# A change to a kernel

A Trainium2 kernel in raw Bass. Each change is traced through the code before it is run; then its result is given, and at the end why.

## The inputs

From the reference program:

~~~python
kernel_name = 'mk_gnn_resnorm_d1_gnn_r8_cb563f'
_drawn_inputs = setup_inputs
def setup_inputs(seed: int=0):
    np.random.seed(seed)
    _w = jnp.asarray
    def _rec_inputs():
        import jax
        import jax.numpy as jnp
        _gk = jax.random.key(seed)
        x = -0.0008691 + 1 * jax.random.normal(jax.random.fold_in(_gk, 1), (12500, 128), jnp.float32)
        _s = jax.random.randint(jax.random.fold_in(_gk, 2), (100000,), 0, 12500, jnp.int32)
        _d = jax.random.randint(jax.random.fold_in(_gk, 3), (100000,), 0, 12500, jnp.int32)
        _loop = jnp.arange(12500, dtype=jnp.int32)
        src = jnp.concatenate([_s, _d, _loop])
        dst = jnp.concatenate([_d, _s, _loop])
        _o = jnp.argsort(dst, stable=True)
        src = src[_o]
        dst = dst[_o]
        return (x, src, dst)
    x, src, dst = _rec_inputs()
    def _L0_gnn_setup():
        import jax, jax.numpy as jnp
        import numpy as np
        N_NODES = 1250
        N_EDGES = 80000
        D_IN = 128
        D_OUT = 128
        key = jax.random.key(seed)
        ks = jax.random.split(key, 8)
        x = jax.random.normal(ks[0], (N_NODES, D_IN), dtype=jnp.float32)
        edge_index = jax.random.randint(ks[1], (2, N_EDGES), 0, N_NODES, dtype=jnp.int64)
        batch = jnp.zeros((N_NODES,), dtype=jnp.int64)
        s_in = 1.0 / np.sqrt(D_IN)
        s_out = 1.0 / np.sqrt(D_OUT)
        W_lin = jax.random.uniform(ks[2], (D_OUT, D_IN), jnp.float32, -s_in, s_in)
        b_lin = jax.random.uniform(ks[3], (D_OUT,), jnp.float32, -s_in, s_in)
        W_gate = jax.random.uniform(ks[4], (1, D_IN), jnp.float32, -s_in, s_in)
        b_gate = jax.random.uniform(ks[5], (1,), jnp.float32, -s_in, s_in)
        W_out = jax.random.uniform(ks[6], (D_OUT, D_OUT), jnp.float32, -s_out, s_out)
        b_out = jax.random.uniform(ks[7], (D_OUT,), jnp.float32, -s_out, s_out)
        return {'x': x, 'edge_index': edge_index, 'batch': batch, 'W_lin': W_lin, 'b_lin': b_lin, 'W_gate': W_gate, 'b_gate': b_gate, 'W_out': W_out, 'b_out': b_out}
    _L0_gnn_all = _L0_gnn_setup()
    _L0_gnn_in = {k: v for k, v in _L0_gnn_all.items() if k in ('W_lin', 'b_lin', 'W_gate', 'b_gate', 'W_out', 'b_out')}
    del _L0_gnn_all
    return {'x': x, 'src': src, 'dst': dst, 'L0_gnn_W_lin': _L0_gnn_in['W_lin'], 'L0_gnn_b_lin': _L0_gnn_in['b_lin'], 'L0_gnn_W_gate': _L0_gnn_in['W_gate'], 'L0_gnn_b_gate': _L0_gnn_in['b_gate'], 'L0_gnn_W_out': _L0_gnn_in['W_out'], 'L0_gnn_b_out': _L0_gnn_in['b_out']}
def setup_inputs(seed=0):
    import zlib
    import numpy as np
    out = dict(_drawn_inputs(seed))
    spreads = {}
    factors = {}
    for name, (base, spread) in spreads.items():
        noise = np.random.default_rng([zlib.crc32(name.encode()), seed]).standard_normal(out[name].shape)
        drawn = base * np.exp(spread * noise) if base else spread * noise
        out[name] = jnp.asarray(drawn.astype(out[name].dtype))
    for name, factor in factors.items():
        out[name] = (out[name] * factor).astype(out[name].dtype)
    return out
~~~

## The kernel

This version passes the check below. Parts that the changes do not touch are left out, as marked.

~~~python
import numpy as np
import concourse.bass as bass
from concourse import mybir
from contextlib import ExitStack
F32 = mybir.dt.float32
BF16 = mybir.dt.bfloat16
I32 = mybir.dt.int32
ALU = mybir.AluOpType
ACT = mybir.ActivationFunctionType
AX = mybir.AxisListType
ENGINE = mybir.EngineType
P = 128
NODES, FEAT, EDGES = 12500, 128, 212500
BLOCKS = -(-NODES // P)
LAST_ROWS = NODES - (BLOCKS - 1) * P
DST_BITS, ROW_BITS, PLACE_BITS = 14, 14, 7
KEY_BASE = 0x40000000
DST_MASK, ROW_MASK, PLACE_MASK, BLOCK_MASK = (1 << DST_BITS) - 1, (1 << ROW_BITS) - 1, P - 1, 127
LAST_KEY = KEY_BASE | (BLOCKS * P - 1) << DST_BITS
LOG_COLS, LOG_ROWS = 8, 7
BIG = 7
LOG_BIG = LOG_COLS + LOG_ROWS
LOG_KEYS = LOG_BIG + 3
BCOLS = 1 << LOG_COLS
COLS = BIG * BCOLS
KEYS = P * COLS
HALF = COLS // 2
BANK = 512
PARTS = [(0, 4), (4, 7)]
LAG = 2
MAIN_COLS = 1656
REST_ROWS, REST_COLS = 14, 38
KEY_COLS = MAIN_COLS + REST_COLS
TAIL_ROWS = 16
T = 40
TILES = -(-EDGES // P)
CHUNKS = -(-TILES // T)
SLOTS = TILES + BLOCKS - 1
ROUNDS = -(-SLOTS // T)
RING = 5
WINDOW = 4
BATCH = 4
NB = T // BATCH
WIDTH = FEAT + 1
ROW = FEAT + 2
NODE_ROWS, NODE_COLS = 125, 100
TURN = 3
X_PARTS = 4
BATCHES = [(at, min(TURN, NODE_COLS - at)) for at in range(0, NODE_COLS, TURN)]
NEG = -1.0e30
FAR = 1.0e6
GB = 7
GROUPS = BLOCKS // GB
Z = 4
def check_shapes():
    assert P * MAIN_COLS + REST_ROWS * REST_COLS == EDGES and NODE_ROWS * NODE_COLS == NODES and EDGES < KEYS and EDGES % P
    assert CHUNKS * T * P < KEYS and (WINDOW - 1) * T >= BLOCKS - 1 and NODES < BLOCKS * P
    assert RING == WINDOW + 1 and SLOTS - 1 <= TILES - 1 + BLOCKS - 1
    assert KEY_COLS <= COLS and PARTS[1][0] * BCOLS <= MAIN_COLS and HALF == GB * FEAT and GB == 7
    assert BLOCKS % GB == 0 and GROUPS % 2 == 0
def tiles_of(c):
    return min(T, TILES - c * T)
def batches_of(n):
    return -(-min(T, SLOTS - n * T) // BATCH)
def last_use(c):
    slot = min(c * T + T - 1 + BLOCKS - 1, SLOTS - 1)
    return sum(batches_of(n) for n in range(slot // T)) + (slot % T) // BATCH + 1
def batches_upto(n):
    return sum(batches_of(m) for m in range(n))
def slots_upto(n):
    return batches_upto(n) * BATCH
def as_float(bits):
    return float(np.array([bits], np.uint32).view(np.float32)[0])
def graph_attention(nc, x, src, dst, w_lin, b_lin, w_gate, b_gate, w_out, b_out, out):
    check_shapes()
    with ExitStack() as ctx:
        def sb(name, shape, dt=F32):
            return ctx.enter_context(nc.sbuf_tensor(name, shape, dt))
        def sem(name):
            return ctx.enter_context(nc.semaphore(name))
        table = nc.dram_tensor("node_table", (NODES, ROW), F32).ap()
        skeys = nc.dram_tensor("sorted_keys", (1 + KEYS + TAIL_ROWS * P,), I32).ap()
# ... lines 83 to 89 left out
        ring = sb("ring", [P, RING * T * ROW])
# ... lines 91 to 93 left out
        early_at = NODE_COLS * ROW
        def early_sb(width, rows=P):
            start = early_at + sum(early.values())
            early[start] = width
            assert start + width <= RING * T * ROW
            return ring[0:rows, start:start + width]
        nodes_t = [early_sb(TURN * NODE_ROWS) for k in range(2)]
        bg = sb("bg", [1, 1])
        iota_i, iota_row = sb("iota_i", [P, P], I32), sb("iota_row", [P, P])
        part_idx_i, part_idx = sb("part_idx_i", [P, 1], I32), sb("part_idx", [P, 1])
        ident = sb("ident", [P, P])
        ones = sb("ones", [P, P])
# ... lines 106 to 113 left out
        zero_key = sb("zero_key", [1, 1], I32)
        eps_col = sb("eps_col", [P, 1])
        k3 = [sb(f"k3_{k}", [T, 3, P], I32) for k in range(2)]
        node_i, node_f = sb("node_i", [T, 3, P], I32), sb("node_f", [T, 3, P])
        dst_r, row_r = sb("dst_r", [T, P], I32), sb("row_r", [T, P], I32)
        prev_place_i, block_i = sb("prev_place_i", [T, 1], I32), sb("block_i", [T, 1], I32)
        dst_f, row_f, block_f = sb("dst_f", [T, P]), sb("row_f", [T, P]), sb("block_f", [T, 1])
        prev_place = [sb(f"prev_place{k}", [T, 1]) for k in range(2)]
        ends = sb("ends", [T, WINDOW])
        ended = sb("ended", [T, WINDOW, T])
        slot_rows = sb("slot_rows", [P, T])
        slot_cols = sb("slot_cols", [1, T])
        base_rows = sb("base_rows", [P, T])
        base_cols = sb("base_cols", [1, T])
        place, wraps = sb("place", [1, T]), sb("wraps", [1, T])
        dve_at = [sb(f"dve_at{k}", [1, T, 2], I32) for k in range(2)]
        pe_at = [sb(f"pe_at{k}", [1, T], I32) for k in range(2)]
        differs = sb("differs", [T, 2, P])
        pen = [sb(f"pen{k}", [T, 2, P]) for k in range(2)]
        pen_tile = [sb(f"pen_tile{k}", [T, P]) for k in range(2)]
        goes_on = [sb(f"goes_on{k}", [T, 1]) for k in range(2)]
        gather_at = [sb(f"gather_at{k}", [P, T], I32) for k in range(2)]
        rows_t = sb("rows_t", [P, RING * T])
        drops = sb("drops", [P, RING * T])
        tile_pen = [sb(f"tile_pen{k}", [1, T]) for k in range(2)]
        run_max, run_max2, seg_max = sb("run_max", [T, P]), sb("run_max2", [T, P]), sb("seg_max", [T, P])
        carry = sb("carry", [1, T + 1])
        carry_col = sb("carry_col", [T, 1])
        drop = sb("drop", [T, 1])
        expo = sb("expo", [T, 2, P])
        weights = [sb(f"weights{k}", [P, T]) for k in range(2)]
        spread = sb("spread", [P, 2 * BATCH, P])
        def group_in(buf, at):
            return buf[:, at:at + GB * FEAT].rearrange("p (c f) -> p c f", f=FEAT)
        in_ring = T * ROW // (GB * FEAT)
# ... lines 149 to 159 left out
        bank = [ctx.enter_context(nc.psum_tensor(f"bank{k}", [P, 512], F32)) for k in range(8)]
        gate_rows = bank[4][0:T, 0:P]
        tile_pen_ps, tile_max_ps = bank[6][0:1, 384:384 + T], bank[5][0:1, 128:128 + T]
        ended_ps = bank[5][:, 256:256 + T]
        carry_ps = bank[5][0:T, 192:193]
        prep_ps = bank[6][:, 0:2 * T].rearrange("p (a t) -> p a t", a=2)
        expo_ps = bank[7][:, 0:2 * T].rearrange("p (a t) -> p a t", a=2)
        def tile_ps(slot):
            return bank[slot // 2][:, (slot % 2) * 256:(slot % 2) * 256 + WIDTH]
        src_loaded, dst_loaded, x_loaded, weights_loaded = sem("src_loaded"), sem("dst_loaded"), [sem(f"x_loaded{q}") for q in range(X_PARTS)], sem("weights_loaded")
# ... lines 170 to 175 left out
        part_stored = [sem(f"part_stored{g}") for g in range(2)]
        sums_blank = sem("sums_blank")
        ends_ready, ended_summed, slots_placed = sem("ends_ready"), sem("ended_summed"), sem("slots_placed")
        k3_loaded = [sem(f"k3_loaded{k}") for k in range(2)]
        k3_used = sem("k3_used")
        prep_done, prep_turned, prep_copied = sem("prep_done"), sem("prep_turned"), sem("prep_copied")
        rows_gathered = [sem(f"rows_gathered{k}") for k in range(RING)]
        gates_turned, run_max_done, tile_max_turned, carry_done, carry_turned = (
            sem("gates_turned"), sem("run_max_done"), sem("tile_max_turned"), sem("carry_done"), sem("carry_turned"))
        expo_done, expo_turned, weights_ready, rows_weighed = sem("expo_done"), sem("expo_turned"), sem("weights_ready"), sem("rows_weighed")
        spread_done, tiles_summed, sums_added = sem("spread_done"), sem("tiles_summed"), sem("sums_added")
# ... lines 187 to 200 left out
        def cols_of(g):
            return slice(PARTS[g][0] * BCOLS, PARTS[g][1] * BCOLS)
        def banks_of(k, back, g):
            lo, hi = PARTS[g][0] * BCOLS, PARTS[g][1] * BCOLS
            for n in range(2):
                at = lo + n * BANK
                yield bank[4 * back + 2 * g + n], at, min(BANK, hi - at), 4 * (k - LOG_COLS - 1) + 2 * back + n + 1
        def loop(engine, start, end):
            return nc.Fori(start, end, engines=[engine], hint_back_edge=True)
        block = ctx.enter_context(nc.Block())
# ... lines 211 to 217 left out
        def _(sp):
# ... lines 219 to 230 left out
            sp.dma_start(skeys[0:1].rearrange("(a n) -> a n", a=1), zero_key[:, :]).then_inc(keys_stored, 16)
            sp.dma_start(skeys[1 + KEYS:].rearrange("(p n) -> p n", n=P), iota_i[0:TAIL_ROWS, :]).then_inc(keys_stored, 16)
            def load_x(g):
                x_set = x_in[set_of[g]]
# ... lines 235 to 239 left out
            def store_keys(g):
                sp.wait_ge(steps_done[g], all_steps)
                lo, hi = PARTS[g]
                sp.dma_start(skeys[1 + lo * P * BCOLS:1 + hi * P * BCOLS].rearrange("(b p c) -> p b c", p=P, c=BCOLS),
                             rows_a.ap().bitcast(I32)[:, cols_of(g)].rearrange("p (b c) -> p b c", c=BCOLS)).then_inc(part_stored[g], 16)
            def load_chunk(c):
                for shift in range(3):
                    sp.dma_start(k3[c % 2][:, shift, :],
                                 skeys[c * T * P + shift:(c + 1) * T * P + shift].rearrange("(t n) -> t n", n=P)).then_inc(k3_loaded[c % 2], 16)
# ... lines 249 to 271 left out
        def _(pool):
            pool.iota(iota_i[:, :], [[1, P]], base=0, channel_multiplier=0)
            pool.iota(part_idx_i[:, :], [[1, 1]], base=0, channel_multiplier=1)
            pool.drain().then_inc(iotas_ready, 1)
            pool.memset(node_rows[:, :, 0:1], 1.0).then_inc(ones_ready, 1)
            pool.wait_ge(table_stored, 16)
            pool.memset(sums, 0.0).then_inc(sums_blank, 1)
            for c in range(CHUNKS):
                pool.wait_ge(prep_copied, c + 1)
                if c >= RING:
                    pool.wait_ge(tiles_summed, last_use(c - RING))
                for t in range(tiles_of(c)):
                    pool.indirect_dma_start(out=chunk_rows[c % RING][:, t, :], out_offset=None, in_=table[:, :],
                                            in_offset=bass.IndirectOffsetOnAxis(ap=gather_at[c % 2][:, t:t + 1], axis=0)
                                            ).then_inc(rows_gathered[c % RING], 16)
            pool.wait_ge(weights_loaded, 16 * 6)
            for g in range(GROUPS):
                pool.wait_ge(x_in[set_of[g]], 16 * (set_of.count(set_of[g]) + (set_of[g] == 2)))
                pool.tensor_tensor(x_at[g], x_at[g], out_bias[:, :].unsqueeze(1).to_broadcast([P, GB, FEAT]), ALU.add).then_inc(x_biased, 1)
            pool.wait_ge(dens_ready, 1)
            for g in range(GROUPS):
                if g >= Z:
                    pool.wait_ge(out_ready, g - Z + 1)
                here = sums[:, g * GB * WIDTH:(g + 1) * GB * WIDTH].rearrange("p (c w) -> p c w", w=WIDTH)
                pool.tensor_tensor(mixed[g % Z], here[:, :, 1:WIDTH],
                                   inv_den[:, g * GB:(g + 1) * GB].unsqueeze(2).to_broadcast([P, GB, FEAT]),
                                   ALU.mult).then_inc(pooled_ready, 1)
                pool.wait_ge(pooled_ready, g + 1)
                pool.wait_ge(x_biased, g + 1)
                pool.tensor_tensor(mixed[g % Z], mixed[g % Z], x_at[g], ALU.add).then_inc(resid_ready, 1)
        @block.scalar
        def _(act):
# ... lines 304 to 309 left out
            act.wait_ge(wo_turned, 1)
            act.activation(wo_t[:, :], bank[4][:, 0:P], ACT.Copy).then_inc(wo_copied, 1)
            act.wait_ge(wc_ready, 1)
            act.activation(wcg[:, 0:FEAT], bank[5][:, 0:P], ACT.Copy).then_inc(wc_copied, 1)
            for c in range(TURN):
                act.activation(row_bias[:, c, 0:FEAT], bank[5][0:1, P:2 * P], ACT.Copy)
# ... lines 316 to 318 left out
            def copy_nodes(b):
                at, n = BATCHES[b]
                act.wait_ge(nodes_turned, b + 1)
                if b >= 2:
                    act.wait_ge(nodes_mixed, b - 1)
                act.activation(nodes_t[b % 2][:, 0:n * NODE_ROWS], bank[b % 2][:, 0:n * NODE_ROWS], ACT.Copy).then_inc(nodes_copied, 1)
            def keep_rows(b):
                at, n = BATCHES[b]
                act.wait_ge(nodes_mixed, b + 1)
                act.activation(node_rows[:, at:at + n, 1:ROW],
                               bank[2 + b % 2][0:NODE_ROWS, 0:n * WIDTH].rearrange("p (n f) -> p n f", f=WIDTH), ACT.Copy).then_inc(rows_kept, 1)
            copy_nodes(0)
            for b in range(len(BATCHES)):
# ... lines 332 to 334 left out
            for k, back, g, _ in turning:
                into = rows_a if back else turn_a
                for ps, at, n, filled in banks_of(k, back, g):
                    act.wait_ge(turned[g], filled)
                    act.activation(into[:, at:at + n], ps[:, 0:n], ACT.Copy).then_inc(turn_copied[g], 1)
            def copy_prep(c):
                act.wait_ge(prep_turned, c + 1)
                act.activation(gather_at[c % 2][:, :], prep_ps[:, 0, :], ACT.Copy)
                act.activation(rows_t[:, c % RING * T:c % RING * T + T], prep_ps[:, 1, :], ACT.Copy)
                act.activation(tile_pen[c % 2][:, :], tile_pen_ps, ACT.Copy)
                act.drain().then_inc(prep_copied, 1)
            def weigh(c):
                act.wait_ge(expo_turned, c + 1)
                act.activation(drops[:, c % RING * T:c % RING * T + T], expo_ps[:, 1, :], ACT.Exp)
                act.activation(weights[c % 2][:, :], expo_ps[:, 0, :], ACT.Exp)
                act.drain().then_inc(weights_ready, 1)
                act.wait_ge(weights_ready, c + 1)
                for t in range(-(-tiles_of(c) // BATCH) * BATCH):
                    row = chunk_rows[c % RING][:, t, 0:WIDTH]
                    last = act.activation(row, row, ACT.Copy, scale=weights[c % 2][:, t:t + 1])
                    if t % BATCH == BATCH - 1:
                        last.then_inc(rows_weighed, 1)
            copy_prep(0)
            for c in range(CHUNKS):
                if c + 1 < CHUNKS:
                    copy_prep(c + 1)
                weigh(c)
            act.activation(warm[:, :], eps_col[:, :], ACT.Sqrt)
            def take_root(g):
                act.wait_ge(var_ready, g + 1)
                act.activation(std[g % 2][:, :], mean_var[g % 2][:, :, 1], ACT.Sqrt, bias=eps_col[:, 0:1]).then_inc(std_ready, 1)
# ... lines 366 to 377 left out
        def _(pe):
            pe.wait_ge(weights_loaded, 16 * 6)
            pe.wait_ge(consts_ready, 1)
            pe.nop(nofuse=True)
            pe.transpose(bank[4][:, 0:P], wo_sb[:, :], ident[:, :]).then_inc(wo_turned, 1)
            pe.wait_ge(wo_copied, 1)
            pe.matmul(bank[5][:, 0:P], lhsT=wl_sb[:, :], rhs=wo_t[:, :], start=True, stop=True)
            pe.matmul(bank[5][0:1, P:2 * P], lhsT=bl_col[:, :], rhs=wo_t[:, :], start=True, stop=True).then_inc(wc_ready, 1)
            def turn_nodes(b):
                at, n = BATCHES[b]
# ... lines 388 to 392 left out
                for c in range(n):
                    last = pe.transpose(bank[b % 2][:, c * NODE_ROWS:(c + 1) * NODE_ROWS], node_x[:, at + c, :],
                                        ident[0:NODE_ROWS, 0:NODE_ROWS])
                last.then_inc(nodes_turned, 1)
            def mix_nodes(b):
                at, n = BATCHES[b]
# ... lines 399 to 403 left out
                for c in range(n):
                    last = pe.matmul(bank[2 + b % 2][0:NODE_ROWS, c * WIDTH:(c + 1) * WIDTH],
                                     lhsT=nodes_t[b % 2][:, c * NODE_ROWS:(c + 1) * NODE_ROWS], rhs=wcg[:, :], start=False, stop=c == n - 1)
                last.then_inc(nodes_mixed, 1)
            pe.wait_ge(wc_copied, 1)
            turn_nodes(0)
# ... lines 410 to 414 left out
            for k, back, g, steps in turning:
# ... lines 416 to 420 left out
                for ps, at, n, _ in banks_of(k, back, g):
                    for q in range(0, n, P):
                        last = pe.transpose(ps[:, q:q + P], from_[:, at + q:at + q + P], ident[:, :])
                    last.then_inc(turned[g], 1)
            def turn_prep(n):
                if n < CHUNKS:
                    pe.wait_ge(prep_done, n + 1)
                    if n > 0:
                        pe.wait_ge(prep_copied, n)
                    pe.nop(nofuse=True)
                    pe.transpose(prep_ps[:, 0, :], dst_f[:, :], ident[0:T, 0:T])
                    pe.transpose(prep_ps[:, 1, :], row_f[:, :], ident[0:T, 0:T])
                    pe.transpose(tile_pen_ps, pen_tile[n % 2][:, P - 1:P], ident[0:T, 0:T]).then_inc(prep_turned, 1)
                pe.wait_ge(ends_ready, n + 1)
                if n > 0:
                    pe.wait_ge(slots_placed, n)
                pe.nop(nofuse=True)
                for k in range(WINDOW):
                    last = pe.matmul(ended_ps, lhsT=ones[0:T, :], rhs=ended[:, k, :], start=k == 0, stop=k == WINDOW - 1)
                last.then_inc(ended_summed, 1)
            def turn_softmax(c):
                pe.wait_ge(rows_gathered[c % RING], 16 * sum(tiles_of(d) for d in range(c % RING, c + 1, RING)))
                pe.nop(nofuse=True)
                pe.transpose(gate_rows, chunk_rows[c % RING][:, :, ROW - 1], ident[:, :]).then_inc(gates_turned, 1)
                pe.wait_ge(run_max_done, c + 1)
                pe.nop(nofuse=True)
                pe.transpose(tile_max_ps, run_max[:, P - 1:P], ident[0:T, 0:T]).then_inc(tile_max_turned, 1)
                pe.wait_ge(carry_done, c + 1)
                pe.nop(nofuse=True)
                pe.transpose(carry_ps, carry[0:1, 0:T], ident[0:1, 0:1]).then_inc(carry_turned, 1)
                pe.wait_ge(expo_done, c + 1)
                pe.nop(nofuse=True)
                pe.transpose(expo_ps[:, 0, :], expo[:, 0, :], ident[0:T, 0:T])
                pe.transpose(expo_ps[:, 1, :], expo[:, 1, :], ident[0:T, 0:T]).then_inc(expo_turned, 1)
            def weighed_for(n, b):
                whole = sum(-(-tiles_of(c) // BATCH) for c in range(min(n, CHUNKS)))
                return whole + (min(b + 1, -(-tiles_of(n) // BATCH)) if n < CHUNKS else 0)
            def sum_slots(n):
                pe.wait_ge(slots_placed, n + 1)
                for b in range(batches_of(n)):
                    pe.wait_ge(spread_done, batches_upto(n) + b + 1)
                    pe.wait_ge(rows_weighed, weighed_for(n, b))
                    pe.wait_ge(sums_added, slots_upto(n) + (b + 1) * BATCH)
                    if b % 2 == 0:
                        pe.nop(nofuse=True)
                        many = min(2, batches_of(n) - b) * BATCH
                        got = nc.values_load_multi_w_load_instructions(
                            pe_at[n % 2][0:1, b * BATCH:b * BATCH + many], engines=[mybir.EngineType.PE], min_val=0,
                            max_val=(RING * T - 1) * ROW, skip_runtime_bounds_check_because="a tile's place in the ring")[1]
                    for u in range(BATCH):
                        slot = (b % 2) * BATCH + u
                        last = pe.matmul(tile_ps(slot), lhsT=spread[:, slot, :], rhs=ring[:, bass.ds(got[slot], WIDTH)],
                                         start=True, stop=True)
                    last.then_inc(tiles_summed, 1)
            turn_prep(0)
            for n in range(ROUNDS):
                if n + 1 < ROUNDS:
                    turn_prep(n + 1)
                if n < CHUNKS:
                    turn_softmax(n)
                sum_slots(n)
        @block.vector
        def _(dve):
            dve.memset(zero_key[:, :], 0).then_inc(zero_ready, 1)
# ... lines 485 to 492 left out
            dve.drain()
            dve.tensor_scalar(ident[:, :], iota_row[:, :], part_idx[:, 0:1], None, ALU.is_equal)
            dve.memset(ends[:, :], -FAR)
            dve.tensor_scalar(base_rows[:, :], iota_row[:, 0:T], float((WINDOW - 1) * T), float(P), ALU.add, ALU.mult)
            dve.tensor_scalar(base_cols[:, :], iota_row[0:1, 0:T], float((WINDOW - 1) * T), float(WIDTH), ALU.add, ALU.mult)
            for k in range(LOG_ROWS):
                dve.tensor_scalar(bit_i[:, k + 1:k + 2], part_idx_i[:, :], k, 1, ALU.logical_shift_right, ALU.bitwise_and)
# ... lines 500 to 511 left out
            def prepare(c):
                k3c, par = k3[c % 2], c % 2
                dve.wait_ge(k3_loaded[par], 48 * (c // 2 + 1))
                own = k3c[:, 1, :]
                dve.tensor_scalar(node_i[:, :, :], k3c[:, :, :], DST_BITS, None, ALU.logical_shift_right)
                dve.tensor_scalar(dst_r[:, :], own, DST_MASK, None, ALU.bitwise_and)
                dve.tensor_scalar(row_r[:, :], own, DST_BITS, ROW_MASK, ALU.logical_shift_right, ALU.bitwise_and)
                dve.tensor_scalar(prev_place_i[:, :], k3c[:, 0, 0:1], DST_BITS, PLACE_MASK, ALU.logical_shift_right, ALU.bitwise_and)
                dve.tensor_scalar(block_i[:, :], k3c[:, 1, P - 1:P], DST_BITS + PLACE_BITS, BLOCK_MASK, ALU.logical_shift_right, ALU.bitwise_and)
                dve.drain().then_inc(k3_used, 1)
                if c > 0:
                    dve.wait_ge(prep_turned, c)
                dve.tensor_copy(node_f[:, :, :], node_i[:, :, :])
                dve.tensor_copy(dst_f[:, :], dst_r[:, :])
                dve.tensor_copy(row_f[:, :], row_r[:, :])
                dve.tensor_copy(prev_place[par][:, :], prev_place_i[:, :])
                dve.tensor_copy(block_f[:, :], block_i[:, :])
                dve.drain()
                dve.tensor_scalar(pen_tile[par][:, :], node_f[:, 1, :], node_f[:, 0, 0:1], NEG, ALU.not_equal, ALU.mult)
                dve.tensor_tensor(differs[:, :, :], node_f[:, 1:2, :].to_broadcast([T, 2, P]), node_f[:, 0:3:2, :], ALU.not_equal)
                dve.tensor_scalar(ends[:, c % WINDOW:c % WINDOW + 1], block_f[:, :], part_idx[0:T, 0:1], float(c * T), ALU.add, ALU.add)
                dve.drain()
                dve.tensor_scalar(pen[par][:, :, :], differs[:, :, :], NEG, None, ALU.mult)
                dve.tensor_scalar(goes_on[par][:, :], pen_tile[par][:, 0:1], 0.0, None, ALU.is_equal)
                dve.drain().then_inc(prep_done, 1)
            def find_ended(n):
                if n >= CHUNKS:
                    dve.memset(ends[:, n % WINDOW:n % WINDOW + 1], FAR)
                    dve.drain()
                if n > 0:
                    dve.wait_ge(ended_summed, n)
                dve.scalar_tensor_tensor(ended[:, :, :], ends[:, :].unsqueeze(2).to_broadcast([T, WINDOW, T]), float(-n * T),
                                         iota_row[0:T, 0:T].unsqueeze(1).to_broadcast([T, WINDOW, T]), ALU.add, ALU.is_lt).then_inc(ends_ready, 1)
            def place_slots(n):
                first = (n - (WINDOW - 1)) % RING * T
                dve.wait_ge(ended_summed, n + 1)
                at = ended_ps
                dve.scalar_tensor_tensor(slot_rows[:, :], at, float(-P), base_rows[:, :], ALU.mult, ALU.add)
                dve.scalar_tensor_tensor(dve_at[n % 2][:, :, 1], at[0:1, :], float(-WIDTH), base_cols[:, :], ALU.mult, ALU.add)
                dve.tensor_scalar(place[:, :], at[0:1, :], float(first), None, ALU.add)
                dve.tensor_scalar(wraps[:, :], at[0:1, :], float(first), float(RING * T), ALU.add, ALU.is_ge)
                dve.drain()
                dve.scalar_tensor_tensor(slot_cols[:, :], wraps[:, :], float(-RING * T), place[:, :], ALU.mult, ALU.add)
                dve.drain()
                dve.tensor_copy(dve_at[n % 2][:, :, 0], slot_cols[:, :])
                dve.tensor_scalar(pe_at[n % 2][:, :], slot_cols[:, :], float(ROW), None, ALU.mult)
                dve.drain().then_inc(slots_placed, 1)
            rows, turns = (rows_a, rows_b), (turn_a, turn_b)
            done = [0, 0]
            def after_last(g):
                if done[g]:
                    dve.wait_ge(steps_done[g], done[g])
            def step_ends(g, ins):
                ins.then_inc(steps_done[g], 1)
                done[g] += 1
            def exchange_mirrored(g, a, b, k):
                va, vb = (v[:, cols_of(g)].rearrange("p (a t j) -> p a t j", t=2, j=1 << (k - 1)) for v in (a, b))
                after_last(g)
                dve.tensor_tensor(vb[:, :, 0, :], va[:, :, 0, :], va[:, :, 1, ::-1], ALU.min)
                step_ends(g, dve.tensor_tensor(vb[:, :, 1, :], va[:, :, 0, ::-1], va[:, :, 1, :], ALU.max))
            def exchange(g, a, b, s):
                va, vb = (v[:, cols_of(g)].rearrange("p (a t j) -> p a t j", t=2, j=1 << s) for v in (a, b))
                after_last(g)
                dve.tensor_tensor(vb[:, :, 0, :], va[:, :, 0, :], va[:, :, 1, :], ALU.min)
                step_ends(g, dve.tensor_tensor(vb[:, :, 1, :], va[:, :, 0, :], va[:, :, 1, :], ALU.max))
# ... lines 577 to 588 left out
            def sign_of(k, n):
                return 1 if k == LOG_KEYS or n >> (k - LOG_BIG) & 1 else -1
# ... lines 591 to 639 left out
            def kinds(k, lengths):
                return [(k, kind, n) for kind, length in lengths for n in range(length)]
            def in_rows(k):
                return kinds(k, (("rows", LOG_COLS),)) + kinds(k + 1, (("signs", 1), ("big", max(0, k + 1 - LOG_BIG))))
# ... lines 644 to 670 left out
            dve.wait_ge(sums_blank, 1)
            dve.drain().then_inc(sums_added, 2 * BATCH)
            def softmax(c):
                par = c % 2
                dve.wait_ge(gates_turned, c + 1)
                dve.tensor_tensor_scan(run_max[:, :], pen[par][:, 0, :], gate_rows, NEG, ALU.add, ALU.max)
                dve.drain().then_inc(run_max_done, 1)
                dve.wait_ge(prep_copied, c + 1)
                dve.wait_ge(tile_max_turned, c + 1)
                dve.tensor_tensor_scan(carry[0:1, 1:T + 1], tile_pen[par][:, :], tile_max_ps, carry[0:1, 0:1], ALU.add, ALU.max)
                dve.drain().then_inc(carry_done, 1)
                dve.wait_ge(carry_turned, c + 1)
                dve.tensor_copy(carry_col[:, :], carry_ps)
                dve.tensor_copy(carry[0:1, 0:1], carry[0:1, T:T + 1])
                dve.drain()
                dve.scalar_tensor_tensor(run_max2[:, :], pen_tile[par][:, :], carry_col[:, 0:1], run_max[:, :], ALU.add, ALU.max)
                dve.drain()
                dve.tensor_tensor_scan(seg_max[:, ::-1], pen[par][:, 1, ::-1], run_max2[:, ::-1], NEG, ALU.add, ALU.max)
                dve.drain()
                dve.tensor_tensor(expo[:, 0, :], gate_rows, seg_max[:, :], ALU.subtract)
                dve.scalar_tensor_tensor(drop[:, :], carry_col[:, :], seg_max[:, 0:1], goes_on[par][:, :], ALU.subtract, ALU.mult)
                dve.drain()
                dve.tensor_scalar(expo[:, 1, :], iota_row[0:T, :], prev_place[par][:, 0:1], drop[:, 0:1], ALU.is_equal, ALU.mult)
                dve.drain().then_inc(expo_done, 1)
            def slot_values(n, b):
                many = min(2, batches_of(n) - b) * BATCH
                got = nc.values_load_multi_w_load_instructions(
                    dve_at[n % 2][0:1, b * BATCH:b * BATCH + many, :].rearrange("p t k -> p (t k)"), engines=[mybir.EngineType.DVE],
                    min_val=0, max_val=(BLOCKS - 1) * WIDTH, skip_runtime_bounds_check_because="a place in the ring, a block times the width")[1]
                return {b * BATCH + k: (nc.s_assert_within(got[2 * k], 0, RING * T - 1, skip_runtime_bounds_check_because="a place in the ring"),
                                        got[2 * k + 1]) for k in range(many)}
            def spread_slot(t, slot, tile):
                return dve.tensor_scalar(spread[:, slot, :], iota_row[:, :], slot_rows[:, t:t + 1],
                                         rows_t[:, bass.ds(tile, 1)], ALU.add, ALU.is_equal)
            def add_slot(n, t, slot, tile, at_col):
                here = sums[:, bass.ds(at_col, WIDTH)]
                dve.wait_ge(sums_added, slots_upto(n) + t + 2 * BATCH)
                dve.scalar_tensor_tensor(here, here, drops[:, bass.ds(tile, 1)], tile_ps(slot), ALU.mult, ALU.add).then_inc(sums_added, 1)
            def add_slots(n, at, first_half):
                end = batches_of(n)
                for b in range(0, 2) if first_half else range(2, end + 2):
                    if b < end and b % 2 == 0:
                        dve.nop(nofuse=True)
                        at.update(slot_values(n, b))
                    if b >= 2:
                        dve.wait_ge(tiles_summed, batches_upto(n) + b - 1)
                    for u in range(BATCH):
                        slot = (b % 2) * BATCH + u
                        if b < end:
                            ins = spread_slot(b * BATCH + u, slot, at[b * BATCH + u][0])
                            if u == BATCH - 1:
                                ins.then_inc(spread_done, 1)
                        if b >= 2:
                            t = (b - 2) * BATCH + u
                            add_slot(n, t, slot, *at[t])
            for n in range(ROUNDS):
                if n + 1 < CHUNKS:
                    prepare(n + 1)
                if n + 1 < ROUNDS:
                    find_ended(n + 1)
                place_slots(n)
                at = {}
                dve.wait_ge(prep_copied, min(n + 1, CHUNKS))
                add_slots(n, at, True)
                if n < CHUNKS:
                    softmax(n)
                    dve.wait_ge(weights_ready, n + 1)
                add_slots(n, at, False)
            dve.drain()
            dens = sums.rearrange("p (b w) -> p b w", w=WIDTH)[:, :, 0]
            dve.tensor_scalar(inv_den[:, :], dens, 1e-16, None, ALU.add)
            dve.drain()
# ... lines 743 to 765 left out
_INS = ['x', 'src', 'dst', 'L0_gnn_W_lin', 'L0_gnn_b_lin', 'L0_gnn_W_gate', 'L0_gnn_b_gate', 'L0_gnn_W_out', 'L0_gnn_b_out']
def kernel(**inputs):
# ... lines 768 to 771 left out
    for name in _INS:
        a = np.ascontiguousarray(inputs[name])
        arrays[f"in_{name}"] = a
        args.append(nc.dram_tensor(f"in_{name}", a.shape, mybir.dt.from_np(a.dtype), kind="ExternalInput").ap())
    out = nc.dram_tensor("out_0", (NODES, FEAT), F32, kind="ExternalOutput").ap()
# ... lines 777 to 780 left out
~~~

## The check

Each version is built for the chip and then run in the instruction-level simulator with its race detector on. The run must end, and the outputs must be finite and agree with the reference within bounds. A version can fail by a data race, a semaphore race, a deadlock, NaN or inf, wrong values, a read of memory that it has not written, or a refusal by the build. The simulator fills memory that was never written with NaN and refuses most reads of bytes that still belong to an earlier tile.

## Change 1, to the kernel above

~~~diff
--- before.py
+++ after.py
@@ -99,7 +99,7 @@
             return ring[0:rows, start:start + width]
         nodes_t = [early_sb(TURN * NODE_ROWS) for k in range(2)]
         bg = sb("bg", [1, 1])
-        iota_i, iota_row = sb("iota_i", [P, P], I32), sb("iota_row", [P, P])
+        iota_i, iota_row = early_sb(P).bitcast(I32), sb("iota_row", [P, P])
         part_idx_i, part_idx = sb("part_idx_i", [P, 1], I32), sb("part_idx", [P, 1])
         ident = sb("ident", [P, P])
         ones = sb("ones", [P, P])
@@ -114,33 +114,37 @@
         zero_key = sb("zero_key", [1, 1], I32)
         eps_col = sb("eps_col", [P, 1])
         k3 = [sb(f"k3_{k}", [T, 3, P], I32) for k in range(2)]
-        node_i, node_f = sb("node_i", [T, 3, P], I32), sb("node_f", [T, 3, P])
+        node_f = sb("node_f", [T, 3, P])
+        node_i = node_f.ap().bitcast(I32)
         dst_r, row_r = sb("dst_r", [T, P], I32), sb("row_r", [T, P], I32)
         prev_place_i, block_i = sb("prev_place_i", [T, 1], I32), sb("block_i", [T, 1], I32)
-        dst_f, row_f, block_f = sb("dst_f", [T, P]), sb("row_f", [T, P]), sb("block_f", [T, 1])
+        dst_f, block_f = sb("dst_f", [T, P]), sb("block_f", [T, 1])
+        row_f = [sb(f"row_f{k}", [T, P]) for k in range(WINDOW)]
+        drop_x = [sb(f"drop_x{k}", [T, P]) for k in range(WINDOW)]
         prev_place = [sb(f"prev_place{k}", [T, 1]) for k in range(2)]
         ends = sb("ends", [T, WINDOW])
         ended = sb("ended", [T, WINDOW, T])
-        slot_rows = sb("slot_rows", [P, T])
+        slot_rows = [sb(f"slot_rows{k}", [P, T]) for k in range(2)]
         slot_cols = sb("slot_cols", [1, T])
+        window_at = sb("window_at", [T, WINDOW, WINDOW])
+        chosen = [sb(f"chosen{k}", [T, WINDOW, T]) for k in range(2)]
+        places = [sb(f"places{k}", [P, T]) for k in range(2)]
         base_rows = sb("base_rows", [P, T])
         base_cols = sb("base_cols", [1, T])
         place, wraps = sb("place", [1, T]), sb("wraps", [1, T])
-        dve_at = [sb(f"dve_at{k}", [1, T, 2], I32) for k in range(2)]
+        dve_at = [sb(f"dve_at{k}", [1, T], I32) for k in range(2)]
         pe_at = [sb(f"pe_at{k}", [1, T], I32) for k in range(2)]
-        differs = sb("differs", [T, 2, P])
         pen = [sb(f"pen{k}", [T, 2, P]) for k in range(2)]
         pen_tile = [sb(f"pen_tile{k}", [T, P]) for k in range(2)]
         goes_on = [sb(f"goes_on{k}", [T, 1]) for k in range(2)]
         gather_at = [sb(f"gather_at{k}", [P, T], I32) for k in range(2)]
-        rows_t = sb("rows_t", [P, RING * T])
-        drops = sb("drops", [P, RING * T])
+        drops = [sb(f"drops{k}", [P, T]) for k in range(2)]
         tile_pen = [sb(f"tile_pen{k}", [1, T]) for k in range(2)]
         run_max, run_max2, seg_max = sb("run_max", [T, P]), sb("run_max2", [T, P]), sb("seg_max", [T, P])
         carry = sb("carry", [1, T + 1])
         carry_col = sb("carry_col", [T, 1])
         drop = sb("drop", [T, 1])
-        expo = sb("expo", [T, 2, P])
+        expo = sb("expo", [T, P])
         weights = [sb(f"weights{k}", [P, T]) for k in range(2)]
         spread = sb("spread", [P, 2 * BATCH, P])
         def group_in(buf, at):
@@ -162,8 +166,8 @@
         tile_pen_ps, tile_max_ps = bank[6][0:1, 384:384 + T], bank[5][0:1, 128:128 + T]
         ended_ps = bank[5][:, 256:256 + T]
         carry_ps = bank[5][0:T, 192:193]
-        prep_ps = bank[6][:, 0:2 * T].rearrange("p (a t) -> p a t", a=2)
-        expo_ps = bank[7][:, 0:2 * T].rearrange("p (a t) -> p a t", a=2)
+        prep_ps, rows_ps = bank[6][:, 0:T], bank[5][:, 320:320 + T]
+        expo_ps, drop_ps = bank[7][:, 0:T], bank[7][:, T:2 * T]
         def tile_ps(slot):
             return bank[slot // 2][:, (slot % 2) * 256:(slot % 2) * 256 + WIDTH]
         src_loaded, dst_loaded, x_loaded, weights_loaded = sem("src_loaded"), sem("dst_loaded"), [sem(f"x_loaded{q}") for q in range(X_PARTS)], sem("weights_loaded")
@@ -176,6 +180,7 @@
         part_stored = [sem(f"part_stored{g}") for g in range(2)]
         sums_blank = sem("sums_blank")
         ends_ready, ended_summed, slots_placed = sem("ends_ready"), sem("ended_summed"), sem("slots_placed")
+        rows_chosen, places_ready, drops_chosen, drops_ready = sem("rows_chosen"), sem("places_ready"), sem("drops_chosen"), sem("drops_ready")
         k3_loaded = [sem(f"k3_loaded{k}") for k in range(2)]
         k3_used = sem("k3_used")
         prep_done, prep_turned, prep_copied = sem("prep_done"), sem("prep_turned"), sem("prep_copied")
@@ -339,15 +344,18 @@
                     act.activation(into[:, at:at + n], ps[:, 0:n], ACT.Copy).then_inc(turn_copied[g], 1)
             def copy_prep(c):
                 act.wait_ge(prep_turned, c + 1)
-                act.activation(gather_at[c % 2][:, :], prep_ps[:, 0, :], ACT.Copy)
-                act.activation(rows_t[:, c % RING * T:c % RING * T + T], prep_ps[:, 1, :], ACT.Copy)
+                act.activation(gather_at[c % 2][:, :], prep_ps, ACT.Copy)
                 act.activation(tile_pen[c % 2][:, :], tile_pen_ps, ACT.Copy)
                 act.drain().then_inc(prep_copied, 1)
+            def keep_drops(n):
+                act.wait_ge(drops_chosen, n + 1)
+                if n >= 2:
+                    act.wait_ge(sums_added, slots_upto(n - 1) + 2 * BATCH)
+                act.activation(drops[n % 2][:, :], drop_ps, ACT.Exp).then_inc(drops_ready, 1)
             def weigh(c):
                 act.wait_ge(expo_turned, c + 1)
-                act.activation(drops[:, c % RING * T:c % RING * T + T], expo_ps[:, 1, :], ACT.Exp)
-                act.activation(weights[c % 2][:, :], expo_ps[:, 0, :], ACT.Exp)
-                act.drain().then_inc(weights_ready, 1)
+                act.activation(weights[c % 2][:, :], expo_ps, ACT.Exp).then_inc(weights_ready, 1)
+                keep_drops(c)
                 act.wait_ge(weights_ready, c + 1)
                 for t in range(-(-tiles_of(c) // BATCH) * BATCH):
                     row = chunk_rows[c % RING][:, t, 0:WIDTH]
@@ -359,6 +367,8 @@
                 if c + 1 < CHUNKS:
                     copy_prep(c + 1)
                 weigh(c)
+            for n in range(CHUNKS, ROUNDS):
+                keep_drops(n)
             act.activation(warm[:, :], eps_col[:, :], ACT.Sqrt)
             def take_root(g):
                 act.wait_ge(var_ready, g + 1)
@@ -428,12 +438,11 @@
                     if n > 0:
                         pe.wait_ge(prep_copied, n)
                     pe.nop(nofuse=True)
-                    pe.transpose(prep_ps[:, 0, :], dst_f[:, :], ident[0:T, 0:T])
-                    pe.transpose(prep_ps[:, 1, :], row_f[:, :], ident[0:T, 0:T])
+                    pe.transpose(prep_ps, dst_f[:, :], ident[0:T, 0:T])
                     pe.transpose(tile_pen_ps, pen_tile[n % 2][:, P - 1:P], ident[0:T, 0:T]).then_inc(prep_turned, 1)
                 pe.wait_ge(ends_ready, n + 1)
                 if n > 0:
-                    pe.wait_ge(slots_placed, n)
+                    pe.wait_ge(places_ready, n)
                 pe.nop(nofuse=True)
                 for k in range(WINDOW):
                     last = pe.matmul(ended_ps, lhsT=ones[0:T, :], rhs=ended[:, k, :], start=k == 0, stop=k == WINDOW - 1)
@@ -450,13 +459,23 @@
                 pe.transpose(carry_ps, carry[0:1, 0:T], ident[0:1, 0:1]).then_inc(carry_turned, 1)
                 pe.wait_ge(expo_done, c + 1)
                 pe.nop(nofuse=True)
-                pe.transpose(expo_ps[:, 0, :], expo[:, 0, :], ident[0:T, 0:T])
-                pe.transpose(expo_ps[:, 1, :], expo[:, 1, :], ident[0:T, 0:T]).then_inc(expo_turned, 1)
+                pe.transpose(expo_ps, expo[:, :], ident[0:T, 0:T]).then_inc(expo_turned, 1)
+            def choose_rows(n):
+                pe.wait_ge(slots_placed, n + 1)
+                pe.nop(nofuse=True)
+                for k in range(WINDOW):
+                    last = pe.matmul(rows_ps, lhsT=row_f[k][:, :], rhs=chosen[n % 2][:, k, :], start=k == 0, stop=k == WINDOW - 1)
+                last.then_inc(rows_chosen, 1)
+            def choose_drops(n):
+                if n > 0:
+                    pe.wait_ge(drops_ready, n)
+                for k in range(WINDOW):
+                    last = pe.matmul(drop_ps, lhsT=drop_x[k][:, :], rhs=chosen[n % 2][:, k, :], start=k == 0, stop=k == WINDOW - 1)
+                last.then_inc(drops_chosen, 1)
             def weighed_for(n, b):
                 whole = sum(-(-tiles_of(c) // BATCH) for c in range(min(n, CHUNKS)))
                 return whole + (min(b + 1, -(-tiles_of(n) // BATCH)) if n < CHUNKS else 0)
             def sum_slots(n):
-                pe.wait_ge(slots_placed, n + 1)
                 for b in range(batches_of(n)):
                     pe.wait_ge(spread_done, batches_upto(n) + b + 1)
                     pe.wait_ge(rows_weighed, weighed_for(n, b))
@@ -473,11 +492,15 @@
                                          start=True, stop=True)
                     last.then_inc(tiles_summed, 1)
             turn_prep(0)
+            choose_rows(0)
             for n in range(ROUNDS):
                 if n + 1 < ROUNDS:
                     turn_prep(n + 1)
                 if n < CHUNKS:
                     turn_softmax(n)
+                choose_drops(n)
+                if n + 1 < ROUNDS:
+                    choose_rows(n + 1)
                 sum_slots(n)
         @block.vector
         def _(dve):
@@ -493,6 +516,12 @@
             dve.drain()
             dve.tensor_scalar(ident[:, :], iota_row[:, :], part_idx[:, 0:1], None, ALU.is_equal)
             dve.memset(ends[:, :], -FAR)
+            for k in range(WINDOW):
+                dve.memset(row_f[k][:, :], 0.0)
+                dve.memset(drop_x[k][:, :], 0.0)
+            for m in range(WINDOW):
+                for k in range(WINDOW):
+                    dve.tensor_scalar(window_at[:, m, k:k + 1], part_idx[0:T, :], float((k - m + WINDOW - 1) % WINDOW * T), None, ALU.add)
             dve.tensor_scalar(base_rows[:, :], iota_row[:, 0:T], float((WINDOW - 1) * T), float(P), ALU.add, ALU.mult)
             dve.tensor_scalar(base_cols[:, :], iota_row[0:1, 0:T], float((WINDOW - 1) * T), float(WIDTH), ALU.add, ALU.mult)
             for k in range(LOG_ROWS):
@@ -521,17 +550,18 @@
                 dve.drain().then_inc(k3_used, 1)
                 if c > 0:
                     dve.wait_ge(prep_turned, c)
+                    dve.wait_ge(rows_chosen, c)
                 dve.tensor_copy(node_f[:, :, :], node_i[:, :, :])
                 dve.tensor_copy(dst_f[:, :], dst_r[:, :])
-                dve.tensor_copy(row_f[:, :], row_r[:, :])
+                dve.tensor_copy(row_f[c % WINDOW][:, :], row_r[:, :])
                 dve.tensor_copy(prev_place[par][:, :], prev_place_i[:, :])
                 dve.tensor_copy(block_f[:, :], block_i[:, :])
                 dve.drain()
                 dve.tensor_scalar(pen_tile[par][:, :], node_f[:, 1, :], node_f[:, 0, 0:1], NEG, ALU.not_equal, ALU.mult)
-                dve.tensor_tensor(differs[:, :, :], node_f[:, 1:2, :].to_broadcast([T, 2, P]), node_f[:, 0:3:2, :], ALU.not_equal)
+                dve.tensor_tensor(pen[par][:, :, :], node_f[:, 1:2, :].to_broadcast([T, 2, P]), node_f[:, 0:3:2, :], ALU.not_equal)
                 dve.tensor_scalar(ends[:, c % WINDOW:c % WINDOW + 1], block_f[:, :], part_idx[0:T, 0:1], float(c * T), ALU.add, ALU.add)
                 dve.drain()
-                dve.tensor_scalar(pen[par][:, :, :], differs[:, :, :], NEG, None, ALU.mult)
+                dve.tensor_scalar(pen[par][:, :, :], pen[par][:, :, :], NEG, None, ALU.mult)
                 dve.tensor_scalar(goes_on[par][:, :], pen_tile[par][:, 0:1], 0.0, None, ALU.is_equal)
                 dve.drain().then_inc(prep_done, 1)
             def find_ended(n):
@@ -545,17 +575,24 @@
             def place_slots(n):
                 first = (n - (WINDOW - 1)) % RING * T
                 dve.wait_ge(ended_summed, n + 1)
+                if n >= 2:
+                    dve.wait_ge(drops_chosen, n - 1)
                 at = ended_ps
-                dve.scalar_tensor_tensor(slot_rows[:, :], at, float(-P), base_rows[:, :], ALU.mult, ALU.add)
-                dve.scalar_tensor_tensor(dve_at[n % 2][:, :, 1], at[0:1, :], float(-WIDTH), base_cols[:, :], ALU.mult, ALU.add)
+                dve.tensor_tensor(chosen[n % 2][:, :, :], at[0:T, :].unsqueeze(1).to_broadcast([T, WINDOW, T]),
+                                  window_at[:, n % WINDOW, :].unsqueeze(2).to_broadcast([T, WINDOW, T]), ALU.is_equal)
+                dve.drain().then_inc(slots_placed, 1)
+                dve.scalar_tensor_tensor(slot_rows[n % 2][:, :], at, float(-P), base_rows[:, :], ALU.mult, ALU.add)
+                dve.scalar_tensor_tensor(dve_at[n % 2][:, :], at[0:1, :], float(-WIDTH), base_cols[:, :], ALU.mult, ALU.add)
                 dve.tensor_scalar(place[:, :], at[0:1, :], float(first), None, ALU.add)
                 dve.tensor_scalar(wraps[:, :], at[0:1, :], float(first), float(RING * T), ALU.add, ALU.is_ge)
                 dve.drain()
                 dve.scalar_tensor_tensor(slot_cols[:, :], wraps[:, :], float(-RING * T), place[:, :], ALU.mult, ALU.add)
                 dve.drain()
-                dve.tensor_copy(dve_at[n % 2][:, :, 0], slot_cols[:, :])
                 dve.tensor_scalar(pe_at[n % 2][:, :], slot_cols[:, :], float(ROW), None, ALU.mult)
-                dve.drain().then_inc(slots_placed, 1)
+            def find_places(n):
+                dve.wait_ge(rows_chosen, n + 1)
+                dve.tensor_tensor(places[n % 2][:, :], rows_ps, slot_rows[n % 2][:, :], ALU.subtract)
+                dve.drain().then_inc(places_ready, 1)
             rows, turns = (rows_a, rows_b), (turn_a, turn_b)
             done = [0, 0]
             def after_last(g):
@@ -687,25 +724,25 @@
                 dve.drain()
                 dve.tensor_tensor_scan(seg_max[:, ::-1], pen[par][:, 1, ::-1], run_max2[:, ::-1], NEG, ALU.add, ALU.max)
                 dve.drain()
-                dve.tensor_tensor(expo[:, 0, :], gate_rows, seg_max[:, :], ALU.subtract)
+                dve.tensor_tensor(expo[:, :], gate_rows, seg_max[:, :], ALU.subtract)
                 dve.scalar_tensor_tensor(drop[:, :], carry_col[:, :], seg_max[:, 0:1], goes_on[par][:, :], ALU.subtract, ALU.mult)
                 dve.drain()
-                dve.tensor_scalar(expo[:, 1, :], iota_row[0:T, :], prev_place[par][:, 0:1], drop[:, 0:1], ALU.is_equal, ALU.mult)
+                if c >= 1:
+                    dve.wait_ge(drops_chosen, c)
+                dve.tensor_scalar(drop_x[c % WINDOW][:, :], iota_row[0:T, :], prev_place[par][:, 0:1], drop[:, 0:1], ALU.is_equal, ALU.mult)
                 dve.drain().then_inc(expo_done, 1)
             def slot_values(n, b):
                 many = min(2, batches_of(n) - b) * BATCH
                 got = nc.values_load_multi_w_load_instructions(
-                    dve_at[n % 2][0:1, b * BATCH:b * BATCH + many, :].rearrange("p t k -> p (t k)"), engines=[mybir.EngineType.DVE],
-                    min_val=0, max_val=(BLOCKS - 1) * WIDTH, skip_runtime_bounds_check_because="a place in the ring, a block times the width")[1]
-                return {b * BATCH + k: (nc.s_assert_within(got[2 * k], 0, RING * T - 1, skip_runtime_bounds_check_because="a place in the ring"),
-                                        got[2 * k + 1]) for k in range(many)}
-            def spread_slot(t, slot, tile):
-                return dve.tensor_scalar(spread[:, slot, :], iota_row[:, :], slot_rows[:, t:t + 1],
-                                         rows_t[:, bass.ds(tile, 1)], ALU.add, ALU.is_equal)
-            def add_slot(n, t, slot, tile, at_col):
+                    dve_at[n % 2][0:1, b * BATCH:b * BATCH + many], engines=[mybir.EngineType.DVE],
+                    min_val=0, max_val=(BLOCKS - 1) * WIDTH, skip_runtime_bounds_check_because="a block times the width")[1]
+                return {b * BATCH + k: got[k] for k in range(many)}
+            def spread_slot(n, t, slot):
+                return dve.tensor_scalar(spread[:, slot, :], iota_row[:, :], places[n % 2][:, t:t + 1], None, ALU.is_equal)
+            def add_slot(n, t, slot, at_col):
                 here = sums[:, bass.ds(at_col, WIDTH)]
                 dve.wait_ge(sums_added, slots_upto(n) + t + 2 * BATCH)
-                dve.scalar_tensor_tensor(here, here, drops[:, bass.ds(tile, 1)], tile_ps(slot), ALU.mult, ALU.add).then_inc(sums_added, 1)
+                dve.scalar_tensor_tensor(here, here, drops[n % 2][:, t:t + 1], tile_ps(slot), ALU.mult, ALU.add).then_inc(sums_added, 1)
             def add_slots(n, at, first_half):
                 end = batches_of(n)
                 for b in range(0, 2) if first_half else range(2, end + 2):
@@ -717,25 +754,31 @@
                     for u in range(BATCH):
                         slot = (b % 2) * BATCH + u
                         if b < end:
-                            ins = spread_slot(b * BATCH + u, slot, at[b * BATCH + u][0])
+                            ins = spread_slot(n, b * BATCH + u, slot)
                             if u == BATCH - 1:
                                 ins.then_inc(spread_done, 1)
                         if b >= 2:
                             t = (b - 2) * BATCH + u
-                            add_slot(n, t, slot, *at[t])
+                            add_slot(n, t, slot, at[t])
+            place_slots(0)
+            find_places(0)
             for n in range(ROUNDS):
                 if n + 1 < CHUNKS:
                     prepare(n + 1)
                 if n + 1 < ROUNDS:
                     find_ended(n + 1)
-                place_slots(n)
                 at = {}
-                dve.wait_ge(prep_copied, min(n + 1, CHUNKS))
                 add_slots(n, at, True)
                 if n < CHUNKS:
                     softmax(n)
+                if n + 1 < ROUNDS:
+                    place_slots(n + 1)
+                if n < CHUNKS:
                     dve.wait_ge(weights_ready, n + 1)
+                dve.wait_ge(drops_ready, n + 1)
                 add_slots(n, at, False)
+                if n + 1 < ROUNDS:
+                    find_places(n + 1)
             dve.drain()
             dens = sums.rearrange("p (b w) -> p b w", w=WIDTH)[:, :, 0]
             dve.tensor_scalar(inv_den[:, :], dens, 1e-16, None, ALU.add)
~~~

### Trace

1. The hunks in order:
- `iota_i` becomes `early_sb(P).bitcast(I32)`, inside `ring`.
- `node_i` becomes a bitcast of `node_f`; `row_f` and the new `drop_x` get WINDOW=4 copies; `slot_rows` gets two.
- `window_at`, `chosen` and `places` are new; `differs` and `rows_t` go; `drops` becomes two [P,T] buffers; `dve_at` and `expo` shrink.
- `rows_ps` is bank 5 columns 320:360; `ended_ps` stays at bank 5 256:296; `drop_ps` is bank 7 40:80 and `expo_ps` bank 7 0:40.
- Semaphores `rows_chosen`, `places_ready`, `drops_chosen`, `drops_ready` are new.
- ACT gains `keep_drops`; PE gains `choose_rows` and `choose_drops`; `turn_prep` waits on `places_ready`.
- DVE gains memsets, `window_at`, an early `slots_placed`, `find_places`, and `place_slots(n + 1)` inside iteration n.

2. `iota_i`: `early_at` is 100*130=13000 and `nodes_t` takes 750, so it starts at 13750. Ring width is 26000. Pool writes it, DVE makes `iota_row`, and SP stores `iota_i[0:TAIL_ROWS, :]`. Could a gather overwrite it first? Gathers wait for `prep_copied`, which follows `k3_loaded` and so key loads. The SP lines between `keys_stored` and `load_chunk` are left out, as are the remaining early allocations; nothing printed shows a fault.

3. `node_i` aliased to `node_f`: the shift writes int bits, `dve.drain().then_inc(k3_used, 1)` follows, then the copy converts in place at identical addresses and width. Earlier readers are in `prepare(c-1)`, already drained. `pen` is likewise written, drained, and scaled in place; `pen[(n+1)%2]` was last read in `softmax(n-1)`, which drained. Both are sound.

4. Selection arithmetic. `place = at + first` with `first = (n-3)%5*40` shows the tile is (n-3)*40+at. Chunk residue k is q chunks into the window, with q=(k-n+3)%4, as in `window_at`. For n=0, slot 0, three columns at -FAR give at=120, so q=3 and k=0: chunk 0, tile 0. For n=5, at=45: q=1, chunk 3, k=3; (3-1+3)%4=1 matches. In late rounds the FAR column keeps the absent chunk unselected. `places` is row minus block*128, compared with iota: the old equality rearranged. Values come out the same. Unwritten copies are memset to 0.0, and an unselected column gives exp(0), finite.

5. Buffer reuse. `prepare(c)` overwrites `row_f[c%4]` (chunk c-4) after `rows_chosen >= c`, meaning `choose_rows(c-1)`, its last user, finished. `softmax(c)` overwrites `drop_x[c%4]` after `drops_chosen >= c`. `place_slots(n)` waits for `drops_chosen >= n-1`, so `choose_drops(n-2)` is done with `chosen[n%2]`. `pe_at[(n+1)%2]` was last loaded in `sum_slots(n-1)`, and DVE waited on all its `tiles_summed`. `drops[n%2]` is rewritten after `sums_added >= slots_upto(n-1)+8`; since 8 is the initial count, all adds of round n-2 are done. Each reuse has its wait.

6. Deadlock? At n=0, PE runs `turn_prep(0)` and then waits in `choose_rows(0)` for `slots_placed` 1; DVE runs `place_slots(0)` on `ended_summed` 1, then `find_places(0)`. In a middle trip PE does `turn_prep(n+1)` (needs `prepare(n+1)`, `find_ended(n+1)`, `places_ready` n+1), then softmax, `choose_drops(n)` on `drops_ready` n, and `choose_rows(n+1)` on `slots_placed` n+2. DVE reaches `place_slots(n+1)` before it needs any of `sum_slots(n)`. ACT runs `keep_drops(n)` before weighing. At the tail, `for n in range(CHUNKS, ROUNDS)` feeds the remaining `drops_ready`. No cycle appears.

7. Bank 5. Is DVE finished reading `ended_ps` when PE writes `rows_ps`? DVE computes `chosen`, then executes `dve.drain().then_inc(slots_placed, 1)`, and only afterwards issues four reads of `at`: `slot_rows` on [128,40], `dve_at`, `place`, `wraps`. PE's `choose_rows` waits only for `pe.wait_ge(slots_placed, n + 1)` and then writes `bank[5][:, 320:320 + T]` on all 128 partitions. `places_ready` comes later and guards only the next `ended_ps` write. So from n=0, PE writes and DVE reads touch bank 5 in the same quadrants with no edge between them. The byte columns are disjoint, 256:296 against 320:360. The Trainium skill's PSUM page says this does not help: two engines on one bank and quadrant collide whatever the address, raising `PSUM_COLLISION`.

8. How close are the two in time? The signal that releases PE is the one after which DVE starts its reads. DVE has four instructions, each with the fixed latency the skill's VectorE page gives; PE has a nop and four small matmuls. Overlap is likely, not merely permitted. Before the change, `slots_placed` came after every read of `ended_ps`, so bank 5 had been kept to one engine at a time.

9. Bank 7. `turn_softmax(c)` ends with the transpose into `expo_ps` and `expo_turned`. ACT then reads `expo_ps` for `weights`. PE meanwhile goes directly to `choose_drops(c)`, which waits only on `drops_ready >= c`, the previous round's copy; for c=0 it waits for nothing. It writes `drop_ps`, also bank 7, all partitions. No wait on `weights_ready` stands in between. This is a second unordered pair, a ScalarE read against a TensorE write. Previously both transposes preceded the one `expo_turned`.

10. Other pairs. `rows_ps` is read by `find_places` after `rows_chosen`; PE could next touch bank 5 in `turn_prep(n+2)`, after `places_ready`, or in `turn_softmax`, after `run_max_done`, both later on DVE. `expo_ps` for n+1 is written after `expo_done`, which follows DVE's `drops_ready` wait, so ACT's read of `drop_ps` is finished. Operands are legal: each DVE instruction has at most one PSUM tensor.

11. Increments of each new semaphore come from compute instructions or drains of a single engine, with monotone counts, so no wait on them is satisfied ambiguously.

12. Weighing: values, reuse and progress hold. What remains is two PSUM bank conflicts, first met at bank 5 in round 0, between `choose_rows(0)` and the trailing reads in `place_slots(0)`, then at bank 7 in the first softmax. Bytes never overlap, so a detector judging only bytes would accept this version; one judging banks would refuse it. The forecast is a data race by PSUM bank conflict.

Verdict before the run: it fails with a data race (chance of passing: 24 in 100).

### Result

The version failed with a data race.

~~~text
PsumBankConflict: PSUM bank conflict (core 0): PE WRITE(bank5) and the earlier DVE READ(bank5) both use PSUM bank 5, partitions 0-31, and nothing orders them: the earlier instruction is DVE instruction #802 and engine PE is only synchronized with DVE instructions through #801.
Prior Instruction I-25523 : DVE TensorScalarPtr out=[dt.float32@slot_rows0_set:[[40, 128], [1, 40]]] in=[dt.float32@bank5_set+256:[[512, 128], [1, 40]], -128, dt.float32@base_rows_set:[[40, 128], [1, 40]]] op0=AluOpType.mult reverse0=False op1=AluOpType.add reverse1=False apply_transpose=False is_tensor_scalar_addr=False is_scalar_tensor_tensor=True is_tensor_tensor_scan=False negate_second_output=False 
Current Instruction I-8729 :  PE Matmult out=[dt.float32@bank5_set+320:[[512, 128], [1, 40]]] in=[dt.float32@chosen0_set:[[160, 40], [1, 40]], dt.float32@row_f0_set:[[128, 40], [1, 128]]] start_tensor_calc=True stop_tensor_calc=False tile_size=(64, 128) tile_position=(0, 0) 
~~~

## Trying a fix

Step 7 found this: DVE #802 is the `slot_rows` read at bank 5 column 256, #801 the `chosen` instruction before the drain raising `slots_placed`, the PE write `rows_ps` at 320. Signalling after the last `ended_ps` read cures it. Step 9's bank 7 pair needs `choose_drops` to await `weights_ready`.

~~~diff
--- before.py
+++ after.py
@@ -468,4 +468,5 @@
                 last.then_inc(rows_chosen, 1)
             def choose_drops(n):
+                pe.wait_ge(weights_ready, min(n + 1, CHUNKS))
                 if n > 0:
                     pe.wait_ge(drops_ready, n)
@@ -581,10 +582,9 @@
                 dve.tensor_tensor(chosen[n % 2][:, :, :], at[0:T, :].unsqueeze(1).to_broadcast([T, WINDOW, T]),
                                   window_at[:, n % WINDOW, :].unsqueeze(2).to_broadcast([T, WINDOW, T]), ALU.is_equal)
-                dve.drain().then_inc(slots_placed, 1)
                 dve.scalar_tensor_tensor(slot_rows[n % 2][:, :], at, float(-P), base_rows[:, :], ALU.mult, ALU.add)
                 dve.scalar_tensor_tensor(dve_at[n % 2][:, :], at[0:1, :], float(-WIDTH), base_cols[:, :], ALU.mult, ALU.add)
                 dve.tensor_scalar(place[:, :], at[0:1, :], float(first), None, ALU.add)
                 dve.tensor_scalar(wraps[:, :], at[0:1, :], float(first), float(RING * T), ALU.add, ALU.is_ge)
-                dve.drain()
+                dve.drain().then_inc(slots_placed, 1)
                 dve.scalar_tensor_tensor(slot_cols[:, :], wraps[:, :], float(-RING * T), place[:, :], ALU.mult, ALU.add)
                 dve.drain()
~~~

The moved increment follows `chosen` and all reads of `ended_ps`, still once a round; `pe_at` reaches PE behind the drain of `find_places` and `spread_done`. The new wait puts ACT's read of `expo_ps` before `drop_ps` is written; `weigh(n)` needs only `expo_turned`, already issued, so no cycle forms. The left-out users of `ring` beside the moved `iota_i`, and values never yet compared, remain the risk; passing is likely. Chance of passing: 83 in 100.

The patched version passed the check.

The run confirms that the patched version passes the check; it was not run on a chip. The patch cures the fault: `slots_placed` now follows the four reads. It gives up their overlap with `choose_rows`, and that of `choose_drops` with the `expo_ps` read; no run tested the bank 7 wait alone. "`weigh(n)` needs only `expo_turned`" is false: `keep_drops` inside it waits for `drops_chosen`; the `weights_ready` increment comes earlier.

## Why change 1 failed

The deciding rule is on the Trainium skill's PSUM page: two engines on one bank and quadrant collide even at different columns, so disjoint bytes need an order too. Before change 1 the signal that released PE came after every read of `ended_ps`, which kept the bank to one engine at a time.

A chip would be harmed too when the accesses coincide: the page reports `PSUM_COLLISION`, status 1004 and wrong data for readers. That was not run here.

The trace in hindsight. The forecast was right, and step 7 decided it by setting the reads after the drain against the wait in `choose_rows`.

Step 2 partly rested on left-out lines and said so; its start of 13750 also assumes that `early` begins empty.

Step 9's second pair, in bank 7, is not in the message. The patched version orders it with `pe.wait_ge(weights_ready, min(n + 1, CHUNKS))` in `choose_drops`; whether the checker would have reported it was not run.

Step 12's doubt is settled: for this pair in PSUM the detector judged the bank and the quadrant, not the bytes.

To carry over. When a semaphore increment is moved earlier, list every PSUM read or write that the same engine still issues after it, and check whether a PSUM access that the increment releases on another engine lands in the same bank and quadrant, even at other columns, with nothing else to order the two.
